# A change to a kernel

A Trainium2 kernel in raw Bass. Each change is traced through the code before it is run; then its result is given, and at the end why.

## The inputs

From the reference program:

~~~python
kernel_name = 'mk_seq_postln_d2_jaxref_r8_07a1cf'
~~~

The reference program's inputs, by name, type and shape:

~~~text
L0_attn_x: float32 [2, 1024, 128]
L0_attn_mask: bool [256, 256]
L0_attn_Wq: float32 [128, 128]
L0_attn_Wk: float32 [128, 128]
L0_attn_Wv: float32 [128, 128]
L0_attn_Wout: float32 [128, 128]
L0_ffn_wqkv: float32 [2, 128, 1536]
L0_ffn_q_scale: float32 [2, 64]
L0_ffn_k_scale: float32 [2, 64]
L0_ffn_wo: float32 [2, 512, 128]
L0_ffn_ln_g: float32 [2, 128]
L0_ffn_ln_b: float32 [2, 128]
L0_ffn_w1: float32 [2, 128, 682]
L0_ffn_b1: float32 [2, 682]
L0_ffn_w2: float32 [2, 341, 128]
L0_ffn_b2: float32 [2, 128]
L1_attn_Wq: float32 [2, 128, 128]
L1_attn_Wk: float32 [128, 128]
L1_attn_Wv: float32 [128, 128]
L1_attn_Wo: float32 [128, 256]
L1_ffn_gate_w: float32 [128, 8]
L1_ffn_fc_w: float32 [8, 128, 512]
L1_ffn_proj_w: float32 [8, 512, 128]
~~~

## The kernel

This version passes the check below. Parts that the changes do not touch are left out, as marked.

~~~python
import concourse.bass as bass
from concourse import mybir
from contextlib import ExitStack
F32 = mybir.dt.float32
BF16 = mybir.dt.bfloat16
ALU = mybir.AluOpType
ACTF = mybir.ActivationFunctionType
AXX = mybir.AxisListType.X
P = 128
D = 128
NB = 2
SEQ = 1024
TPB = SEQ // P
NT = NB * TPB
BANK = 512
# ... lines 16 to 18 left out
H0, DH0 = 16, 8
GH = 4
NG = H0 // GH
# ... lines 22 to 28 stand in the diff
WIN = 64
# ... lines 30 to 35 stand in the diff
NE, FF, TOPK = 8, 4 * D, 2
# ... lines 37 to 43 stand in the diff
class Queue:
    when = {}
    latest = 0.0
    def __init__(self, sems, cost):
        self.items, self.reached, self.sems, self.cost, self.clock = [], {}, sems, cost, 0.0
    def __call__(self, method, *args, after=(), sem=None, by=1, **kw):
# ... lines 50 to 53 left out
        Queue.latest = self.clock + tail
        self.items.append((method, args, kw, (sem, by)))
        if sem is None:
            return None
        self.sems[sem].count += by
        Queue.when[sem, self.sems[sem].count] = Queue.latest
        return sem, self.sems[sem].count
# ... lines 61 to 65 left out
    def play(self, eng):
        for method, a, kw, last in self.items:
            if method is None:
                eng.wait_ge(self.sems[a].handle, kw)
            else:
                ins = method(*a, **kw)
                if last[0] is not None:
                    ins.then_inc(self.sems[last[0]].handle, last[1])
# ... lines 74 to 78 left out
def pe_cost(method, args):
    out, stationary = args[0], args[1]
    n = columns(out)
    if method.__name__ == "transpose":
# ... lines 83 to 89 stand in the diff
    return 0.84 * columns(args[0]) + 150, 100.0
def pool_cost(method, args):
    return (2900.0 if ALU.pow in args else 2.1 * columns(args[0]) + 60), 100.0
# ... lines 93 to 96 left out
        self.bufs = bufs
        self.free = [[] for _ in bufs]
# ... lines 99 to 102 left out
    def get(self):
        while not self.order:
            yield
        return self.take()
    def give(self, i, *after):
        self.free[i] = list(after)
        self.order.append(i)
def need(ready, key):
    while key not in ready:
        yield
    return ready[key]
def interleave(lanes):
    state = [dict(todo=list(pieces), width=width, live=[]) for pieces, width in lanes]
    now, order = 0.0, 0
    stuck = set()
    while True:
        for st in state:
            while st["todo"] and len(st["live"]) < st["width"]:
                order += 1
                st["live"].append([now, order, st["todo"].pop(0)])
        live = [(p, st) for st in state for p in st["live"]]
        if not live:
            return
        free = [(p, st) for p, st in live if p[1] not in stuck]
        assert free, "nothing can go on"
        piece, st = min(free, key=lambda ps: (ps[0][0] + AGE * st_index(ps), ps[0][1]))
        now = max(now, piece[0])
        Queue.latest = -1.0
        try:
            ready = next(piece[2])
        except StopIteration:
            st["live"].remove(piece)
            stuck.clear()
            continue
        if Queue.latest < 0 and ready is None:
            stuck.add(piece[1])
        else:
            stuck.clear()
            piece[0] = max(piece[0], Queue.latest if ready is None else ready)
# ... lines 142 to 145 left out
def program(nc, T):
    ctx = ExitStack()
    with ctx:
        names = {}
        def sb(name, shape, dt=F32):
            return ctx.enter_context(nc.sbuf_tensor(name, shape, dt))
# ... lines 152 to 155 left out
        sems = Sems()
        PE, DV, AC, GP, SP = (Queue(sems, cost) for cost in (pe_cost, dve_cost, act_cost, pool_cost, dma_cost))
        mm, tr = nc.tensor.matmul, nc.tensor.transpose
        vec, act, gps, sync = nc.vector, nc.scalar, nc.gpsimd, nc.sync
        banks = Ring([ctx.enter_context(nc.psum_tensor(f"bank{i}", [P, BANK], F32)) for i in range(8)])
# ... lines 161 to 167 stand in the diff
        xin = sb("xin", [P, NT, D])
        def load(dst, src, sem):
            return SP(sync.dma_start, dst, src, sem=sem, by=16)
        ld_x = load(x[:, :, :], T["x"].rearrange("b (t p) d -> p (b t) d", p=P), "ld_x")
# ... lines 172 to 181 left out
        ld_const = load(lower[:, :, :], T["c_lower"], "ld_const")
        stat = Ring([sb(f"stat{i}", [P, 10]) for i in range(8)])
        minus_half = sb("minus_half", [P, 2 * H1])
        mh_ready = GP(gps.memset, minus_half[:, :], -0.5, sem="minus_half")
        x_ready = {t: ld_x for t in range(NT)}
        def transposed(t, dst, after, sem):
            i, bank, free = yield from banks.get()
            done = PE(tr, bank[:, 0:P], x[:, t, :], ident[:, :], after=[x_ready[t], ld_id, *free], sem="pe_xT")
            done = AC(act.copy, dst, bank[:, 0:P], after=[done, *after], sem=sem)
            banks.give(i, done)
            return done
        def deviation(src, after, st):
            d = DV(vec.bn_stats, st[:, 0:6], src, after=after, sem="ln_stat")
# ... lines 195 to 197 left out
            return read, GP(gps.tensor_tensor, st[:, 8:9], st[:, 9:10], minus_half[:, 0:1], ALU.pow,
                            after=[d, mh_ready], sem="ln_rstd")
        def layer_norm(t, done):
            si, st, free = yield from stat.get()
            _, r = deviation(x[:, t, :], [done, *free], st)
# ... lines 203 to 207 left out
        def stage_out():
            for b in range(NB):
                ts = slice(b * TPB, (b + 1) * TPB)
                o = SP(sync.dma_start, T["out"][b].rearrange("(t p) d -> p t d", p=P), x[:, ts, :],
                       after=[x_ready[t] for t in range(b * TPB, (b + 1) * TPB)], sem="store", by=16)
            SP.wait(o)
        def done_all():
            return [(name, s.count) for name, s in sems.items() if s.count]
# ... lines 216 to 230 stand in the diff
            m = PE(mm, bank[:, P:2 * P], zt[:, :], wout0[:, :], start=True, stop=True, after=[e], sem="a_out")
            zT.give(zi, m)
            d = DV(vec.scalar_tensor_tensor, x[:, t, :], x[:, t, :], 2.0, bank[:, P:2 * P], ALU.mult,
                   ALU.add, after=[m], sem="a_res")
            banks.give(i, d)
            yield
            yield from layer_norm(t, d)
            tile_done[-1, t] = True
        local_weights = ExitStack()
        def lw(name, shape, dt=F32):
            return local_weights.enter_context(nc.sbuf_tensor(name, shape, dt))
        wqkv = [lw(f"b_wqkv{l}", [P, 3 * INNER]) for l in range(DEPTH)]
        wo = [lw(f"b_wo{l}", [P, INNER // P, D]) for l in range(DEPTH)]
        w1 = [lw(f"b_w1{l}", [P, 2 * HID]) for l in range(DEPTH)]
        w2 = [lw(f"b_w2{l}", [HCH, 3, D]) for l in range(DEPTH)]
# ... lines 246 to 283 stand in the diff
            def rb(name, shape, dt=F32):
                return region.enter_context(nc.sbuf_tensor(name, shape, dt))
            xT = rb("a_xT", [P, SEQ])
            parts = [rb(f"a_parts{j}", [P, SPLIT, SEQ], BF16) for j in range(2)]
# ... lines 288 to 294 stand in the diff
            QT = BANK // P
            mx = [rb(f"a_mx{i}", [P, 2, GH * QT]) for i in range(2)]
            nmax = rb("a_nmax", [P, GH * QT])
# ... lines 298 to 309 stand in the diff
            xT_free = []
            def project(b):
                nonlocal parts_free, xT_free
                ts = range(b * TPB, (b + 1) * TPB)
# ... lines 314 to 317 left out
                for j in range(2):
                    for half in range(SEQ // BANK):
                        i, bank, free = (yield from banks.get())
                        cols = slice(half * BANK, (half + 1) * BANK)
                        m = PE(mm, bank[:, :], wqkv0[:, j, :], xT[:, cols], start=True, stop=True,
                               after=[xt, ld_w0, *free], sem="a_qk")
                        d = DV(vec.tensor_copy, parts[j][:, 0, cols], bank[:, :], after=[m, *parts_free], sem="a_split")
                        d = DV(vec.tensor_tensor, rest[:, half, :], bank[:, :], parts[j][:, 0, cols], ALU.subtract,
                               after=[d], sem="a_split")
                        banks.give(i, d)
                        d = DV(vec.tensor_copy, parts[j][:, 1, cols], rest[:, half, :], after=[d], sem="a_split")
# ... lines 329 to 335 stand in the diff
                    i, bank, free = (yield from banks.get())
                    m = PE(mm, bank[:, 0:D], xT[:, j * P:(j + 1) * P], wqkv0[:, 2, :], start=True, stop=True,
                           after=[xt, ld_w0, *free], sem="a_v")
                    v_ready[t] = AC(act.copy, vaug[b][:, j, :, 0:DH0],
                                    bank[:, 0:D].rearrange("p (h d) -> p h d", h=H0), after=[m, vz[b]], sem="a_vcopy")
                    banks.give(i, v_ready[t])
                    yield
                xT_free = [m]
# ... lines 344 to 363 stand in the diff
                nonlocal mrow_free, m_free
                u = g // (NG // 2)
                mxb = mx[part]
                yield from need(gathered, (b, u))
                hu = (g * GH) % UH
                for hh in range(GH):
# ... lines 370 to 377 stand in the diff
                            banks.give(i, d)
                            yield PE.clock
                n = DV(vec.tensor_tensor, nmax[:, :], mxb[:, 0, :], mxb[:, 1, :], ALU.max, after=[d, *mrow_free],
                       sem="a_max2")
                i, bank, free = yield from banks.get()
                m = PE(tr, bank[0:GH * QT, 0:P], nmax[:, :], ident[:, :], after=[n, *free], sem="a_maxT")
                mrow_free = [m]
                d = DV(vec.tensor_scalar, mrest[:, :], bank[0:GH * QT, 0:P], -1.0, None, ALU.mult, after=[m],
                       sem="a_mneg")
                banks.give(i, d)
                d = DV(vec.tensor_copy, mpart[:, 0, :], mrest[:, :], after=[d, *m_free], sem="a_msplit")
                d = DV(vec.tensor_tensor, mrest[:, :], mrest[:, :], mpart[:, 0, :], ALU.subtract, after=[d],
                       sem="a_msplit")
                d = DV(vec.tensor_copy, mpart[:, 1, :], mrest[:, :], after=[d], sem="a_msplit")
# ... lines 392 to 398 stand in the diff
                m_free = [r]
                yield
            oT_free = []
            def attend(b, g, half):
                nonlocal oT_free
                u = g // (NG // 2)
                scale = 1.0 / float(DH0) ** 0.5
# ... lines 406 to 418 left out
                for kt in range(TPB):
                    tiles = []
# ... lines 421 to 429 stand in the diff
                        banks.give(i, e)
                        tiles.append((pi, pbuf, e))
# ... lines 432 to 437 left out
                e = AC(act.copy, oT[:, :], obank[:, :], after=[m, *oT_free], sem="a_oT")
# ... lines 439 to 441 left out
                for q in range(QT):
                    m = PE(tr, bank[:, q * P:(q + 1) * P], oT[:, q * P:(q + 1) * P], ident[:, :], after=[e, *free],
# ... lines 444 to 459 stand in the diff
                if g % (NG // 2) == NG // 2 - 1 and half == 1:
                    aug_free[b, u] = [("a_sT", sems["a_sT"].count), ("a_smax", sems["a_smax"].count)]
            units = [(b, g, half) for b in range(NB) for g in range(NG) for half in range(2)]
            def prepare(b):
                yield from project(b)
                for u in range(2):
# ... lines 466 to 477 stand in the diff
            hTa = [rb(f"b_hTa{b}", [P, SEQ + 1]) for b in range(NB)]
            hTf = [rb(f"b_hTf{b}", [P, SEQ + 1]) for b in range(NB)]
            ring = lambda name, shape, n: Ring([rb(f"{name}{i}", shape) for i in range(n)])
            sq = ring("b_sq", [P, INNER], 2)
            t1 = ring("b_t1", [P, INNER], 2)
            t2 = ring("b_t2", [P, INNER], 2)
# ... lines 484 to 494 stand in the diff
            nn = ring("f_n", [P, D], 3)
            nT = ring("f_nT", [P, P], 3)
            gl = ring("f_g", [HCH, 3, P], 3)
            uT = ring("f_u", [HCH, 3, P], 3)
# ... lines 499 to 508 stand in the diff
                j = t % TPB
                i, bank, free = yield from banks.get()
                m = PE(tr, bank[:, 0:P], x[:, t, :], ident[:, :], after=[x_ready[t], *free], sem="pe_xT")
                half = D // 2
                AC(act.copy, hT[0:half, j * P:(j + 1) * P], bank[0:half, 0:P], after=[m, b_zero, *free_of], sem="b_hT")
                h = AC(act.copy, hT[half:P, j * P + 1:(j + 1) * P + 1], bank[half:P, 0:P], sem="b_hT")
# ... lines 515 to 517 left out
            def local_layer(b, l, j):
                t = b * TPB + j
                yield from need(tile_done, (l - 1, t))
                if l == 0:
                    kept[t] = GP(gps.tensor_copy, xin[:, t, :], x[:, t, :], after=[x_ready[t]], sem="b_keep")
# ... lines 523 to 531 left out
                for part in range(2):
# ... lines 533 to 535 left out
                    qi, s, qfree = yield from sq.get()
                    a = AC(act.square, s[:, :], bank[:, :], after=[m, *qfree], sem="b_sq")
                    v = bank[:, :].rearrange("p (h d) -> p h d", h=H1)
                    half = DH1 // 2
# ... lines 540 to 543 left out
                    DV(vec.tensor_tensor, a1[:, :].rearrange("p (h d) -> p h d", h=H1), v, table(0, 0, DH1),
                       ALU.mult, after=[a, tables[l], *free1], sem="b_rot")
# ... lines 546 to 551 left out
                    d = DV(vec.reduce_sum, sst[:, part * H1:(part + 1) * H1],
                           s[:, :].rearrange("p (h d) -> p h d", h=H1), AXX, after=[a, *sfree], sem="b_ss")
# ... lines 554 to 560 left out
                d = GP(gps.tensor_tensor, sst[:, :], sst[:, :], minus_half[:, :], ALU.pow, after=[d, mh_ready],
                       sem="b_rn")
                i, bank, free = yield from banks.get()
# ... lines 564 to 685 stand in the diff
                           sem="b_oTT")
                oo.give(oi, m)
                ci, ot, cfree = yield from ooT.get()
                e = AC(act.copy, ot[:, :, :].rearrange("p c t -> p (c t)"), bank[:, :], after=[m, *cfree], sem="b_oT")
# ... lines 690 to 706 left out
                xb = GP(gps.tensor_tensor, x[:, t, :], x[:, t, :], b2b[l][:, :], ALU.add,
                        after=[("pe_xT", sems["pe_xT"].count), x_ready[t], ld_b2b[l]], sem="f_b2")
# ... lines 709 to 713 left out
                _, r_ = deviation(bank[:, 0:P], [m, *sfree], st)
                yield
                ni, nb_, nfree = yield from nn.get()
# ... lines 717 to 724 left out
                ni, nt, nfree = yield from nT.get()
                n_ = DV(vec.tensor_scalar, nt[:, :], bank[:, 0:P], ln[l][:, 0:1], ln[l][:, 1:2], ALU.mult, ALU.add,
# ... lines 727 to 730 left out
                for c in range(3):
                    n = HIDC[c]
                    lo = HID + c * HCH
# ... lines 734 to 736 left out
                for c in range(3):
                    n = HIDC[c]
                    lo = c * HCH
# ... lines 740 to 743 left out
                for c in range(3):
                    n = HIDC[c]
                    a = AC(act.activation, gb[0:n, c, :], gbank[0:n, c * P:(c + 1) * P], ACTF.Gelu,
                           bias=b1[l][0:n, 3 + c:4 + c], scale=1.0, after=[m, *gfree], sem="f_gelu")
# ... lines 748 to 750 left out
                for c in range(3):
                    n = HIDC[c]
                    d = DV(vec.scalar_tensor_tensor, u[0:n, c, :], abank[0:n, c * P:(c + 1) * P], b1[l][0:n, c:c + 1],
                           gb[0:n, c, :], ALU.add, ALU.mult, after=[ma, a, *ufree], sem="f_u")
# ... lines 755 to 767 left out
                if l == DEPTH - 1:
                    d = DV(vec.tensor_tensor, x[:, t, :], x[:, t, :], xin[:, t, :], ALU.add, after=[x_ready[t], kept[t]],
# ... lines 770 to 776 stand in the diff
        region = ExitStack()
        with region:
# ... lines 779 to 798 left out
            for b in range(NB):
                c_one = GP(gps.memset, vc[b][:, :, HS:HS + 1], 1.0, sem="c_one")
            qk_done, vc_done, res = {}, {}, {}
            def rope(b, j):
                t = b * TPB + j
                xi, xt, xfree = yield from xTc.get()
# ... lines 805 to 815 left out
                       ALU.mult, after=[m, vc_done[t], ld_rope, *f1], sem="c_rot")
# ... lines 817 to 819 left out
                           after=f2, sem="c_rot")
# ... lines 821 to 1001 left out
        SP.wait(*done_all())
        block = ctx.enter_context(nc.Block())
        @block.sync
        def _(eng):
            SP.play(eng)
        @block.tensor
        def _(eng):
            PE.play(eng)
        @block.vector
        def _(eng):
            DV.play(eng)
        @block.scalar
        def _(eng):
            AC.play(eng)
        @block.gpsimd
        def _(eng):
            GP.play(eng)
_NAMES = {"x": "L0_attn_x", "Wq": "L0_attn_Wq", "Wk": "L0_attn_Wk", "Wv": "L0_attn_Wv", "Wout": "L0_attn_Wout",
          "wqkv": "L0_ffn_wqkv", "q_scale": "L0_ffn_q_scale", "k_scale": "L0_ffn_k_scale", "wo": "L0_ffn_wo",
          "ln_g": "L0_ffn_ln_g", "ln_b": "L0_ffn_ln_b", "w1": "L0_ffn_w1", "b1": "L0_ffn_b1", "w2": "L0_ffn_w2",
          "b2": "L0_ffn_b2", "gate_w": "L1_ffn_gate_w", "fc_w": "L1_ffn_fc_w", "proj_w": "L1_ffn_proj_w"}
def constants():
# ... lines 1024 to 1035 stand in the diff
    c["c_lower"] = np.broadcast_to((e[None, :] < e[:, None]).astype(f), (P, NE, NE)).copy()
    half = np.arange(0, DH1, 2, dtype=f)
    inv = (f(1.0) / f(10000.0) ** (half / f(DH1))).astype(f)
# ... lines 1039 to 1063 left out
def kernel(**inputs):
# ... lines 1065 to 1070 left out
    T = {k[3:]: nc.dram_tensor(k, v.shape, mybir.dt.from_np(v.dtype), kind="ExternalInput").ap()
         for k, v in arrays.items()}
    T["out"] = nc.dram_tensor("out", (NB, SEQ, D), F32, kind="ExternalOutput").ap()
    program(nc, T)
    return launch(nc, [arrays], core_ids=[0]).results[0]["out"]
~~~

## The check

Each version is built for the chip and then run in the instruction-level simulator with its race detector on. The run must end, and the outputs must be finite and agree with the reference within bounds. A version can fail by a data race, a semaphore race, a deadlock, NaN or inf, wrong values, a read of memory that it has not written, or a refusal by the build. The simulator fills memory that was never written with NaN and refuses most reads of bytes that still belong to an earlier tile.

## Change 1, to the kernel above

~~~diff
--- before.py
+++ after.py
@@ -22,7 +22,9 @@
 STRIP = 32
 SPLIT = 3
 QK_ROWS = SPLIT * SPLIT * DH0
-AUG = QK_ROWS + SPLIT
+PAD_ROWS = -(-QK_ROWS // STRIP) * STRIP
+AUG = PAD_ROWS + SPLIT
+LEAD = 44
 DEPTH = 2
 H1, DH1 = 8, 64
 INNER = H1 * DH1
@@ -30,6 +32,8 @@
 HID = int(D * 4 * 2 / 3)
 HCH = -(-HID // 3)
 HIDC = [min(HCH, HID - c * HCH) for c in range(3)]
+BLK = WIN
+SPAN = WIN + BLK
 KEYS = WIN + P
 QK_SCALE = 8.0
 NKV, HS = 2, 128
@@ -37,7 +41,8 @@
 FCH = FF // P
 CHUNK = 512
 WIDTH = 3
-AGE = 1000.0
+KTN, VAN, PPN, PTN = 4, 4, 6, 5
+AGE = 300.0
 class Sem:
     def __init__(self, handle):
         self.handle, self.count = handle, 0
@@ -83,7 +88,11 @@
         return n / 1.2, 230.0
     if stationary.dtype == BF16:
         return n / 2.4 + 3, 230.0
-    return (n / 0.6 / 3.6 if out.shape[0] <= STRIP else max(n, 128) / 0.6) + 3, 230.0
+    if out.shape[0] <= STRIP:
+        return n / 0.6 / 3.6, 230.0
+    if out.shape[0] == BLK:
+        return (134.0 if n == SPAN else 77.0), 230.0
+    return max(n, 128) / 0.6 + 3, 230.0
 def dve_cost(method, args):
     return 1.04 * max(columns(a) for a in args[:2] if hasattr(a, "shape")) + 70, 100.0
 def act_cost(method, args):
@@ -161,7 +170,7 @@
         ident = sb("ident", [P, P])
         identb = sb("identb", [P, P], BF16)
         ones_row = sb("ones_row", [1, P])
-        local_mask = sb("local_mask", [P, 2, 2, KEYS], BF16)
+        local_mask = sb("local_mask", [P, 2, H1 // 2, SPAN], BF16)
         causal_mask = sb("causal_mask", [P, P], BF16)
         lower = sb("lower", [P, NE, NE])
         x = sb("x", [P, NT, D])
@@ -216,15 +225,14 @@
         def fence(tokens):
             for q in (SP, GP, PE, DV, AC):
                 q.wait(*tokens)
-        z = sb("a_z", [P, TPB, D])
+        z = xin
         zT = Ring([sb(f"a_zT{i}", [P, P]) for i in range(2)])
+        nmax_ready = {}
         z_ready, tile_done = {}, {}
-        z_free = {}
         def output_tile(t):
             b, j = divmod(t, TPB)
             i, bank, free = yield from banks.get()
-            m = PE(tr, bank[:, 0:P], z[:, j, :], ident[:, :], after=[z_ready[b], *free], sem="a_zTT")
-            z_free[b] = [m]
+            m = PE(tr, bank[:, 0:P], z[:, t, :], ident[:, :], after=[z_ready[b], *free], sem="a_zTT")
             zi, zt, zfree = yield from zT.get()
             e = AC(act.copy, zt[:, :], bank[:, 0:P], after=[m, *zfree], sem="a_zT")
             yield
@@ -246,38 +254,40 @@
         b1 = [lw(f"b_b1{l}", [HCH, 6]) for l in range(DEPTH)]
         ln = [lw(f"b_ln{l}", [P, 2]) for l in range(DEPTH)]
         scales = [lw(f"b_scales{l}", [P, 2, DH1]) for l in range(DEPTH)]
-        ld_w = []
-        for l in range(DEPTH):
-            s = f"ld_layer{l}"
-            load(wqkv[l][:, :], T["wqkv"][l], s)
-            for j, n in enumerate(("q_scale", "k_scale")):
-                load(scales[l][:, j, :], T[n][l:l + 1, :].to_broadcast([P, DH1]), s)
-            load(wo[l][:, :, :], T["wo"][l].rearrange("(c p) d -> p c d", p=P), s)
-            load(w1[l][:, :], T["w1"][l], s)
-            for c in range(3):
-                n = HIDC[c]
-                load(w2[l][0:n, c, :], T["w2"][l][c * HCH:c * HCH + n, :], s)
-                for j in range(2):
-                    lo = j * HID + c * HCH
-                    load(b1[l][0:n, 3 * j + c:3 * j + c + 1],
-                         T["b1"][l:l + 1, lo:lo + n].rearrange("a n -> n a"), s)
-            load(ln[l][:, 0:1], T["ln_g"][l:l + 1, :].rearrange("a n -> n a"), s)
-            ld_w.append(load(ln[l][:, 1:2], T["ln_b"][l:l + 1, :].rearrange("a n -> n a"), s))
         rot = [lw(f"b_rot{l}", [P, 4, TPB, DH1]) for l in range(DEPTH)]
         b2b = [lw(f"b_b2b{l}", [P, D]) for l in range(DEPTH)]
-        tables = []
-        for l in range(DEPTH):
-            tab_in = load(rot[l][:, :, :, :], T["c_rot"], f"ld_rot{l}")
-            load(b2b[l][:, :], T["b2"][l:l + 1, :].to_broadcast([P, D]), f"ld_b2b{l}")
-            half = DH1 // 2
-            for j in range(2):
-                c, s, g = 2 * j, 2 * j + 1, scales[l][:, j, :]
-                for tab, lo, src in ((c, 0, g[:, 0:half]), (c, half, g[:, half:]), (s, 0, g[:, half:]),
-                                     (s, half, g[:, 0:half])):
-                    d = DV(vec.tensor_tensor, rot[l][:, tab, :, lo:lo + half], rot[l][:, tab, :, lo:lo + half],
-                           src.unsqueeze(1).to_broadcast([P, TPB, half]), ALU.mult,
-                           after=[tab_in, ld_w[l]], sem="b_fold")
-            tables.append(d)
+        ld_w, tables = [], []
+        def load_layers():
+            yield from need(nmax_ready, (0, 0, 0))
+            for l in range(DEPTH):
+                s = f"ld_layer{l}"
+                load(wqkv[l][:, :], T["wqkv"][l], s)
+                for j, n in enumerate(("q_scale", "k_scale")):
+                    load(scales[l][:, j, :], T[n][l:l + 1, :].to_broadcast([P, DH1]), s)
+                load(wo[l][:, :, :], T["wo"][l].rearrange("(c p) d -> p c d", p=P), s)
+                load(w1[l][:, :], T["w1"][l], s)
+                for c in range(3):
+                    n = HIDC[c]
+                    load(w2[l][0:n, c, :], T["w2"][l][c * HCH:c * HCH + n, :], s)
+                    for j in range(2):
+                        lo = j * HID + c * HCH
+                        load(b1[l][0:n, 3 * j + c:3 * j + c + 1],
+                             T["b1"][l:l + 1, lo:lo + n].rearrange("a n -> n a"), s)
+                load(ln[l][:, 0:1], T["ln_g"][l:l + 1, :].rearrange("a n -> n a"), s)
+                ld_w.append(load(ln[l][:, 1:2], T["ln_b"][l:l + 1, :].rearrange("a n -> n a"), s))
+            for l in range(DEPTH):
+                tab_in = load(rot[l][:, :, :, :], T["c_rot"], f"ld_rot{l}")
+                load(b2b[l][:, :], T["b2"][l:l + 1, :].to_broadcast([P, D]), f"ld_b2b{l}")
+                half = DH1 // 2
+                for j in range(2):
+                    c, s, g = 2 * j, 2 * j + 1, scales[l][:, j, :]
+                    for tab, lo, src in ((c, 0, g[:, 0:half]), (c, half, g[:, half:]), (s, 0, g[:, half:]),
+                                         (s, half, g[:, 0:half])):
+                        d = GP(gps.tensor_tensor, rot[l][:, tab, :, lo:lo + half], rot[l][:, tab, :, lo:lo + half],
+                               src.unsqueeze(1).to_broadcast([P, TPB, half]), ALU.mult,
+                               after=[tab_in, ld_w[l]], sem="b_fold")
+                tables.append(d)
+                yield
         ld_b2b = [(f"ld_b2b{l}", 16) for l in range(DEPTH)]
         region = ExitStack()
         with region:
@@ -288,7 +298,8 @@
             rest = rb("a_rest", [P, 2, BANK])
             UH = H0 // 2
             HALVES = SEQ // BANK
-            aug = [[rb(f"a_aug{u}{j}", [AUG, HALVES, UH, BANK], BF16) for j in range(2)] for u in range(2)]
+            augq = [rb(f"a_augq{u}", [AUG, HALVES, UH, BANK], BF16) for u in range(2)]
+            augk = [rb(f"a_augk{u}", [AUG, UH, SEQ], BF16) for u in range(2)]
             vaug = [rb(f"a_v{b}", [P, TPB, H0, STRIP]) for b in range(NB)]
             probs = Ring([rb(f"a_p{i}", [P, BANK]) for i in range(9)])
             oT = rb("a_oT", [P, BANK])
@@ -298,12 +309,18 @@
             mrest = rb("a_mrest", [GH * QT, P])
             mpart = rb("a_mpart", [GH * QT, SPLIT, P], BF16)
             rden = rb("a_rden", [P, QT, GH])
-            scratch = [nc.dram_tensor(f"a_scratch{j}", [NB, SPLIT, P, SEQ], BF16).ap() for j in range(2)]
-            vz = [GP(gps.memset, vaug[b][:, :, :, :], 0.0, sem="vaug_zero") for b in range(NB)]
-            vz = [GP(gps.memset, vaug[b][:, :, :, DH0:DH0 + 1], 1.0, after=[vz[b]], sem="vaug_one")
-                  for b in range(NB)]
+            scratch = [nc.dram_tensor(f"a_scratch{j}", [NB, P, SPLIT, SEQ], BF16).ap() for j in range(2)]
+            strip = slice(PAD_ROWS - STRIP, PAD_ROWS)
+            vz, pad_zero, ones = [], [], []
+            last = mh_ready
             for u in range(2):
-                ld_ones = load(aug[u][1][QK_ROWS:AUG, :, :, :], T["c_augones"], "ld_augones")
+                k0 = DV(vec.memset, augk[u][strip, :, :], 0.0, sem="pad_zero_k")
+                ones.append(DV(vec.memset, augk[u][PAD_ROWS:AUG, :, :], 1.0, sem="pad_ones"))
+                last = GP(gps.memset, augq[u][strip, :, :, :], 0.0, after=[last], sem="pad_zero_q")
+                pad_zero.append([last, k0])
+                vz.append(GP(gps.memset, vaug[u][:, :, :, :], 0.0, after=[last], sem="vaug_zero"))
+                vz[u] = GP(gps.memset, vaug[u][:, :, :, DH0:DH0 + 1], 1.0, after=[vz[u]], sem="vaug_one")
+                last = vz[u]
             v_ready, sc_ready = {}, {}
             scratch_free = {}
             parts_free = []
@@ -329,7 +346,7 @@
                         d = DV(vec.tensor_tensor, parts[j][:, 2, cols], rest[:, half, :], parts[j][:, 1, cols],
                                ALU.subtract, after=[d], sem="a_split")
                         yield
-                    sc_ready[b, j] = SP(sync.dma_start, scratch[j][b].rearrange("s p t -> p s t"), parts[j][:, :, :],
+                    sc_ready[b, j] = SP(sync.dma_start, scratch[j][b], parts[j][:, :, :],
                                         after=[d], sem=f"scratch{b}{j}", by=16)
                 parts_free = [sc_ready[b, 0], sc_ready[b, 1]]
                 for j, t in enumerate(ts):
@@ -344,20 +361,27 @@
             aug_ready, gathered = {}, {}
             aug_free = {}
             def gather(b, u):
-                for j in range(2):
-                    for a in range(SPLIT):
-                        for c in range(SPLIT):
-                            row = (a * SPLIT + c) * DH0
-                            src = scratch[j][b, (a, c)[j], u * UH * DH0:(u + 1) * UH * DH0, :]
-                            for half in range(HALVES):
-                                cols = slice(half * BANK, (half + 1) * BANK)
-                                aug_ready[b, u] = SP(sync.dma_start, aug[u][j][row:row + DH0, half, :, :],
-                                                     src[:, cols].rearrange("(h d) t -> d h t", d=DH0),
-                                                     after=[sc_ready[b, j], *aug_free.get((b - 1, u), [])],
-                                                     sem=f"gather{b}{u}", by=16)
+                rows = SPLIT * DH0
+                free = [*pad_zero[u], *aug_free.get((b - 1, u), [])]
+                heads = slice(u * UH * DH0, (u + 1) * UH * DH0)
+                src_q = scratch[0][b, heads].rearrange("(h d) s t -> (d s) h t", d=DH0)
+                src_k = scratch[1][b, heads].rearrange("(h d) s t -> (d s) h t", d=DH0)
+                for i in range(SPLIT):
+                    for half in range(HALVES):
+                        SP(sync.dma_start, augq[u][i * rows:(i + 1) * rows, half, :, :],
+                           src_q[:, :, half * BANK:(half + 1) * BANK], after=[sc_ready[b, 0], *free],
+                           sem=f"gather{b}{u}", by=16)
+                for i in range(SPLIT):
+                    if i == 0:
+                        moves = [(slice(0, rows), slice(0, rows))]
+                    else:
+                        moves = [(slice(i * rows + s, (i + 1) * rows, SPLIT), slice((s + i) % SPLIT, rows, SPLIT))
+                                 for s in range(SPLIT)]
+                    for dst, src in moves:
+                        aug_ready[b, u] = SP(sync.dma_start, augk[u][dst, :, :], src_k[src, :, :],
+                                             after=[sc_ready[b, 1], *free], sem=f"gather{b}{u}", by=16)
                 gathered[b, u] = True
                 yield
-            nmax_ready = {}
             mrow_free = []
             m_free = []
             def maxima(b, g, part):
@@ -370,8 +394,8 @@
                     for qt in range(QT):
                         for half in range(HALVES):
                             i, bank, free = yield from banks.get()
-                            m = PE(mm, bank[:, :], aug[u][0][0:QK_ROWS, part, hu + hh, qt * P:(qt + 1) * P],
-                                   aug[u][1][0:QK_ROWS, half, hu + hh, :], start=True, stop=True,
+                            m = PE(mm, bank[:, :], augq[u][0:PAD_ROWS, part, hu + hh, qt * P:(qt + 1) * P],
+                                   augk[u][0:PAD_ROWS, hu + hh, half * BANK:(half + 1) * BANK], start=True, stop=True,
                                    after=[aug_ready[b, u], *free], sem="a_smax")
                             c = hh * QT + qt
                             d = DV(vec.reduce_max, mxb[:, half, c:c + 1], bank[:, :], AXX, after=[m], sem="a_max")
@@ -392,7 +416,7 @@
                 d = DV(vec.tensor_tensor, mpart[:, 2, :], mrest[:, :], mpart[:, 1, :], ALU.subtract, after=[d],
                        sem="a_msplit")
                 for s in range(SPLIT):
-                    dst = aug[u][0][QK_ROWS + s:QK_ROWS + s + 1, part, hu:hu + GH, :]
+                    dst = augq[u][PAD_ROWS + s:PAD_ROWS + s + 1, part, hu:hu + GH, :]
                     r = SP(sync.dma_start, dst.rearrange("a h (t q) -> a (h t) q", q=P), mpart[:, s, :],
                            after=[d], sem=f"mrows{b}{g}{part}", by=16)
                 nmax_ready[b, g, part] = r
@@ -421,9 +445,9 @@
                     for hh in range(GH):
                         hu = (g * GH + hh) % UH
                         i, bank, free = yield from banks.get()
-                        m = PE(mm, bank[:, :], aug[u][1][:, kt // QT, hu, kt % QT * P:(kt % QT + 1) * P],
-                               aug[u][0][:, half, hu, :], start=True, stop=True,
-                               after=[nmax_ready[b, g, half], ld_ones, *free], sem="a_sT")
+                        m = PE(mm, bank[:, :], augk[u][:, hu, kt * P:(kt + 1) * P],
+                               augq[u][:, half, hu, :], start=True, stop=True,
+                               after=[nmax_ready[b, g, half], ones[u], *free], sem="a_sT")
                         pi, pbuf, pfree = yield from probs.get()
                         e = AC(act.activation, pbuf[:, :], bank[:, :], ACTF.Exp, scale=scale, after=[m, *pfree],
                                sem="a_exp")
@@ -444,16 +468,14 @@
                            sem="a_oTT")
                 oT_free = [m]
                 yield
-                if b:
-                    yield from need(tile_done, (-1, b * TPB - 1))
                 o = bank[:, :].rearrange("p (q h c) -> p q h c", q=QT, h=GH)
                 d = DV(vec.reciprocal, rden[:, :, :], o[:, :, :, DH0], after=[m], sem="a_rden")
-                zz = z[:, half * QT:(half + 1) * QT, g * STRIP:(g + 1) * STRIP]
+                zz = z[:, b * TPB + half * QT:b * TPB + (half + 1) * QT, g * STRIP:(g + 1) * STRIP]
                 zz = zz.rearrange("p q (h c) -> p q h c", h=GH)
                 for q in range(QT):
                     d = DV(vec.tensor_tensor, zz[:, q], o[:, q, :, 0:DH0],
                            rden[:, q, :].unsqueeze(2).to_broadcast([P, GH, DH0]), ALU.mult,
-                           after=[d, *z_free.get(b - 1, [])], sem="a_z")
+                           after=[d], sem="a_z")
                 banks.give(i, d)
                 if (g, half) == (NG - 1, 1):
                     z_ready[b] = d
@@ -466,12 +488,23 @@
                     if b:
                         yield from need(aug_free, (b - 1, u))
                     yield from gather(b, u)
-            def outputs(b):
+            def outputs(b, j):
                 yield from need(z_ready, b)
-                for j in range(TPB):
-                    yield from output_tile(b * TPB + j)
-            interleave([([prepare(b) for b in range(NB)], 1), ([maxima(*u) for u in units], 1),
-                        ([attend(*u) for u in units], 1), ([outputs(0)], 1)])
+                yield from output_tile(b * TPB + j)
+            def units_in_step():
+                done = [0, 0]
+                todo = [(p for u in units for p in maxima(*u)), (p for u in units for p in attend(*u))]
+                live = [True, True]
+                while any(live):
+                    lane = 0 if live[0] and (done[0] <= done[1] + LEAD or not live[1]) else 1
+                    ready = next(todo[lane], "end")
+                    if ready == "end":
+                        live[lane] = False
+                        continue
+                    done[lane] += Queue.latest >= 0
+                    yield ready
+            interleave([([prepare(b) for b in range(NB)], 1), ([units_in_step()], 1), ([load_layers()], 1),
+                        ([outputs(0, j) for j in range(TPB)], 2)])
             fence(done_all())
         region = ExitStack()
         with region:
@@ -484,11 +517,12 @@
             ss = ring("b_ss", [P, 2 * H1], 6)
             rq = ring("b_r", [P, 2, INNER], 3)
             qT = ring("b_qT", [P, H1 // 2, P], 4)
-            kT = [ring(f"b_kT{b}_", [P, H1 // 2, P], 4) for b in range(NB)]
-            vv = [ring(f"b_vv{b}_", [P, H1, DH1 + 1], 5) for b in range(NB)]
-            pp = ring("b_p", [P, 2, 2 * P], 6)
-            pT = ring("b_pT", [P, 2, 2, P], 9)
-            mxl = ring("b_mx", [P, 4], 6)
+            kT = [ring(f"b_kT{b}_", [P, H1 // 2, KEYS], KTN) for b in range(NB)]
+            vv = ring("b_vv", [P, H1, DH1 + 1], 5)
+            va = [ring(f"b_va{b}_", [P, H1, DH1 + 1], VAN) for b in range(NB)]
+            pp = ring("b_p", [P, H1 // 2, SPAN], PPN)
+            pT = ring("b_pT", [P, H1 // 2, P], PTN)
+            mxl = ring("b_mx", [P, H1], 6)
             rdl = ring("b_rd", [P, H1], 4)
             oo = ring("b_o", [P, INNER], 2)
             ooT = ring("b_oT", [P, INNER // P, P], 2)
@@ -499,10 +533,13 @@
             for b in range(NB):
                 GP(gps.memset, hTa[b][:, 0:1], 0.0, sem="b_zero")
                 GP(gps.memset, hTf[b][:, 0:1], 0.0, sem="b_zero")
-                for v in vv[b].bufs:
+                for v in va[b].bufs:
+                    win_zero = DV(vec.memset, v[0:WIN, :, 0:DH1], 0.0, sem="b_win_zero")
                     GP(gps.memset, v[:, :, DH1:DH1 + 1], 1.0, sem="b_zero")
-            for p in pp.bufs:
-                b_zero = GP(gps.memset, p[:, :, 0:WIN], 0.0, sem="b_zero")
+                for k in kT[b].bufs:
+                    GP(gps.memset, k[:, :, 0:WIN], 0.0, sem="b_zero")
+            for v in vv.bufs:
+                b_zero = GP(gps.memset, v[:, :, DH1:DH1 + 1], 1.0, sem="b_zero")
             hTa_free, hTf_free, hTa_done, hTf_done, kept = {}, {}, {}, {}, {}
             k_tile, v_tile = {}, {}
             def shifted(t, hT, free_of):
@@ -564,122 +601,123 @@
                 m = PE(mm, bank[:, :], hTa[b][:, j * P:(j + 1) * P], wqkv[l][:, 2 * INNER:], start=True, stop=True,
                        after=free, sem="b_qkv")
                 hTa_free[b, l, j] = m
-                vi, vb, vfree = yield from vv[b].get()
-                e = AC(act.copy, vb[:, :, 0:DH1], bank[:, :].rearrange("p (h d) -> p h d", h=H1),
-                       after=[m, b_zero, *vfree], sem="b_v")
-                banks.give(i, e)
-                v_tile[b, l, j] = (vi, vb, e)
-                yield
+                vi, vb, vfree = yield from vv.get()
+                v_done = AC(act.copy, vb[:, :, 0:DH1], bank[:, :].rearrange("p (h d) -> p h d", h=H1),
+                            after=[m, b_zero, *vfree], sem="b_v")
+                banks.give(i, v_done)
+                yield
+                if j == 0:
+                    v_tile[b, l, j] = (yield from va[b].get())
+                    k_tile[b, l, j] = (yield from kT[b].get())
+                vai, vab, vafree = yield from need(v_tile, (b, l, j))
+                va_done = DV(vec.tensor_copy, vab[P - BLK:, :, 0:DH1], vb[0:BLK, :, 0:DH1],
+                             after=[v_done, b_zero, win_zero, *vafree], sem="b_va")
+                if j < TPB - 1:
+                    n_, nb_, nfree = yield from va[b].get()
+                    nd = DV(vec.tensor_copy, nb_[0:WIN, :, 0:DH1], vb[P - WIN:, :, 0:DH1],
+                            after=[v_done, b_zero, win_zero, *nfree], sem="b_va")
+                    v_tile[b, l, j + 1] = (n_, nb_, [*nfree, nd])
                 rv = r[:, :, :].rearrange("p a (h d) -> p (a h) d", h=H1)
                 d = DV(vec.tensor_tensor, rv, rv, sst[:, :].unsqueeze(2).to_broadcast([P, 2 * H1, DH1]),
                        ALU.mult, after=[d, g], sem="b_scale")
                 ss.give(si, d)
                 yield
-                ki, kb, kfree = yield from kT[b].get()
+                ki, kb, kfree = yield from need(k_tile, (b, l, j))
                 qi, qb, qfree = yield from qT.get()
+                if j < TPB - 1:
+                    nki, nkb, nkfree = yield from kT[b].get()
                 for part in range(2):
                     i, bank, free = yield from banks.get()
                     for c in range(INNER // P):
                         m = PE(tr, bank[:, c * P:(c + 1) * P], r[:, part, c * P:(c + 1) * P], ident[:, :],
                                after=[d, *free], sem="b_qkT")
-                    e = AC(act.copy, (qb, kb)[part][:, :, :], bank[:, :].rearrange("p (c t) -> p c t", t=P),
-                           after=[m, *(qfree, kfree)[part]], sem="b_qkTc")
-                    banks.give(i, e)
+                    turned = bank[:, :].rearrange("p (c t) -> p c t", t=P)
+                    e = AC(act.copy, (qb[:, :, :], kb[:, :, WIN:])[part], turned,
+                           after=[m, b_zero, *(qfree, kfree)[part]], sem="b_qkTc")
+                    if part and j < TPB - 1:
+                        e2 = AC(act.copy, nkb[:, :, 0:WIN], turned[:, :, P - WIN:], after=[b_zero, *nkfree],
+                                sem="b_qkTc")
+                        k_tile[b, l, j + 1] = (nki, nkb, [*nkfree, e2])
+                        banks.give(i, e2)
+                    else:
+                        banks.give(i, e)
                     yield
                 rq.give(ri, m)
-                k_tile[b, l, j] = (ki, kb, e)
-                if j:
-                    pki, pkb, pke = yield from need(k_tile, (b, l, j - 1))
-                    pvi, pvb, pve = yield from need(v_tile, (b, l, j - 1))
-                pts = {}
-                last = None
-                for grp in range(2):
-                    b0 = yield from banks.get()
-                    b1_ = yield from banks.get()
-                    held = (b0, b1_)
-                    xi, mxb, mfree = yield from mxl.get()
-                    for i, bank, free in held:
-                        PE(mm, bank[:, 0:2 * KEYS], identb[:, :],
-                           local_mask[:, 0 if j else 1, :, :].rearrange("p a k -> p (a k)"), start=True, stop=False,
-                           after=[ld_const, *free])
-                    for p2 in range(2):
-                        p = 2 * grp + p2
-                        if j:
-                            for hp in range(2):
-                                rows = slice(hp * DH1, (hp + 1) * DH1)
-                                PE(mm, held[hp][1][:, p2 * KEYS:p2 * KEYS + WIN], qb[rows, p, :],
-                                   pkb[rows, p, P - WIN:], start=False, stop=False, after=[e, pke])
-                        for hp in range(2):
-                            rows = slice(hp * DH1, (hp + 1) * DH1)
-                            m = PE(mm, held[hp][1][:, p2 * KEYS + WIN:(p2 + 1) * KEYS], qb[rows, p, :], kb[rows, p, :],
-                                   start=False, stop=(p2 == 1), after=[e], sem="b_s")
-                            if p2:
-                                d = DV(vec.reduce_max, mxb[:, 2 * hp:2 * hp + 2],
-                                       held[hp][1][:, 0:2 * KEYS].rearrange("p (a k) -> p a k", a=2), AXX,
-                                       after=[m, *mfree], sem="b_max")
-                    d = DV(vec.tensor_scalar, mxb[:, :], mxb[:, :], -QK_SCALE, None, ALU.mult, after=[d],
-                           sem="b_nmax")
-                    yield
-                    for p2 in range(2):
-                        p = 2 * grp + p2
-                        pi, pb, pfree = yield from pp.get()
-                        for hp in range(2):
-                            i, bank, _ = held[hp]
-                            x_ = AC(act.activation, pb[:, hp, WIN:], bank[:, p2 * KEYS:(p2 + 1) * KEYS], ACTF.Exp,
-                                    bias=mxb[:, 2 * hp + p2:2 * hp + p2 + 1], scale=QK_SCALE,
-                                    after=[d, b_zero, *pfree], sem="b_exp")
-                            if p2:
-                                banks.give(i, x_)
-                        if p2:
-                            mxl.give(xi, x_)
-                        yield
-                        i, bank, free = yield from banks.get()
-                        for k in range(4):
-                            m = PE(tr, bank[:, k * P:(k + 1) * P], pb[:, k // 2, (k % 2) * P:(k % 2 + 1) * P],
-                                   ident[:, :], after=[x_, *free], sem="b_pT")
-                        pp.give(pi, m)
-                        ti, pt, tfree = yield from pT.get()
-                        dst = pt[:, :, :, :].rearrange("p a c q -> p (a c q)")
-                        if p % 2:
-                            c = AC(act.copy, dst, bank[:, :], after=[m, *tfree], sem="b_pTa")
-                        else:
-                            c = DV(vec.tensor_copy, dst, bank[:, :], after=[m, *tfree], sem="b_pTd")
-                        banks.give(i, c)
-                        pts[p] = (ti, pt, c)
-                        yield
-                qT.give(qi, ("b_s", sems["b_s"].count))
-                if j:
-                    kT[b].give(pki, ("b_s", sems["b_s"].count))
-                if j == TPB - 1:
-                    kT[b].give(ki, ("b_s", sems["b_s"].count))
+                held = []
+                for hp in range(2):
+                    held.append((yield from banks.get()))
+                xi, mxb, mfree = yield from mxl.get()
+                for i, bank, free in held:
+                    PE(mm, bank[:, :], identb[:, :],
+                       local_mask[:, 0 if j else 1, :, :].rearrange("p a k -> p (a k)"), start=True, stop=False,
+                       after=[ld_const, *free])
+                for p in range(H1 // 2):
+                    for hp in range(2):
+                        rows = slice(hp * DH1, (hp + 1) * DH1)
+                        for n in range(P // BLK):
+                            m = PE(mm, held[hp][1][n * BLK:(n + 1) * BLK, p * SPAN:(p + 1) * SPAN],
+                                   qb[rows, p, n * BLK:(n + 1) * BLK], kb[rows, p, n * BLK:n * BLK + SPAN],
+                                   start=False, stop=(p == H1 // 2 - 1), after=[e, *kfree], sem="b_s")
+                qT.give(qi, m)
+                kT[b].give(ki, m)
+                yield
+                for hp in range(2):
+                    d = DV(vec.reduce_max, mxb[:, hp * 4:(hp + 1) * 4],
+                           held[hp][1][:, :].rearrange("p (a k) -> p a k", k=SPAN), AXX, after=[m, *mfree],
+                           sem="b_max")
+                d = DV(vec.tensor_scalar, mxb[:, :], mxb[:, :], -QK_SCALE, None, ALU.mult, after=[d],
+                       sem="b_nmax")
+                yield
+                pbs = []
+                for hp in range(2):
+                    pi, pb, pfree = yield from pp.get()
+                    i, bank, _ = held[hp]
+                    for p in range(H1 // 2):
+                        x_ = AC(act.activation, pb[:, p, :], bank[:, p * SPAN:(p + 1) * SPAN], ACTF.Exp,
+                                bias=mxb[:, 4 * hp + p:4 * hp + p + 1], scale=QK_SCALE, after=[d, *pfree],
+                                sem="b_exp")
+                    banks.give(i, x_)
+                    pbs.append((pi, pb, x_))
+                    yield
+                mxl.give(xi, x_)
+                pts = []
+                for hp, (pi, pb, x_) in enumerate(pbs):
+                    i, bank, free = yield from banks.get()
+                    for p in range(H1 // 2):
+                        m = PE(tr, bank[:, p * P:(p + 1) * P], pb[:, p, :], ident[:, :], after=[x_, *free],
+                               sem="b_pT")
+                    pp.give(pi, m)
+                    yield
+                    ti, pt, tfree = yield from pT.get()
+                    dst = pt[:, :, :].rearrange("p a q -> p (a q)")
+                    if hp:
+                        c = AC(act.copy, dst, bank[:, :], after=[m, *tfree], sem="b_pTa")
+                    else:
+                        c = DV(vec.tensor_copy, dst, bank[:, :], after=[m, *tfree], sem="b_pTd")
+                    banks.give(i, c)
+                    pts.append((ti, pt, c))
+                    yield
                 rdi, rd, rdfree = yield from rdl.get()
                 oi, o, ofree = yield from oo.get()
-                for q in range(2):
+                for hp, (ti, pt, c) in enumerate(pts):
                     i, bank, free = yield from banks.get()
-                    for h4 in range(4):
-                        h_ = 4 * q + h4
-                        ti, pt, c = pts[h_ // 2]
-                        out = bank[:, h4 * (DH1 + 1):(h4 + 1) * (DH1 + 1)]
-                        vi, vb, ve = v_tile[b, l, j]
-                        if j:
-                            PE(mm, out, pt[P - WIN:, h_ % 2, 0, :], pvb[P - WIN:, h_, :], start=True, stop=False,
-                               after=[c, pve, *free])
-                        m = PE(mm, out, pt[:, h_ % 2, 1, :], vb[:, h_, :], start=(j == 0), stop=True,
-                               after=[c, ve, *free], sem="b_o")
-                        if h_ % 2:
-                            pT.give(ti, m)
+                    for p in range(H1 // 2):
+                        for n, v in enumerate((vab, vb)):
+                            m = PE(mm, bank[n * BLK:(n + 1) * BLK, p * (DH1 + 1):(p + 1) * (DH1 + 1)],
+                                   pt[:, p, n * BLK:(n + 1) * BLK], v[:, 2 * p + hp, :], start=True, stop=True,
+                                   after=[c, v_done, va_done, *vafree, *free], sem="b_o")
+                    pT.give(ti, m)
+                    yield
                     bv = bank[:, 0:4 * (DH1 + 1)].rearrange("p (h d) -> p h d", h=4)
-                    d = DV(vec.reciprocal, rd[:, 4 * q:4 * q + 4], bv[:, :, DH1], after=[m, *rdfree], sem="b_rden")
-                    d = DV(vec.tensor_tensor, o[:, 4 * q * DH1:4 * (q + 1) * DH1].rearrange("p (h d) -> p h d", h=4),
-                           bv[:, :, 0:DH1], rd[:, 4 * q:4 * q + 4].unsqueeze(2).to_broadcast([P, 4, DH1]), ALU.mult,
+                    d = DV(vec.reciprocal, rd[:, 4 * hp:4 * hp + 4], bv[:, :, DH1], after=[m, *rdfree], sem="b_rden")
+                    d = DV(vec.tensor_tensor, o[:, :].rearrange("p (a b d) -> p a b d", b=2, d=DH1)[:, :, hp, :],
+                           bv[:, :, 0:DH1], rd[:, 4 * hp:4 * hp + 4].unsqueeze(2).to_broadcast([P, 4, DH1]), ALU.mult,
                            after=[d, *ofree], sem="b_on")
                     banks.give(i, d)
                     yield
                 rdl.give(rdi, d)
-                if j:
-                    vv[b].give(pvi, m)
-                if j == TPB - 1:
-                    vv[b].give(vi, m)
+                vv.give(vi, m)
+                va[b].give(vai, m)
                 i, bank, free = yield from banks.get()
                 for c in range(INNER // P):
                     m = PE(tr, bank[:, c * P:(c + 1) * P], o[:, c * P:(c + 1) * P], ident[:, :], after=[d, *free],
@@ -770,7 +808,7 @@
                            sem="b_add")
                     yield from layer_norm(t, d)
                 tile_done[l, t] = True
-            interleave([([outputs(NB - 1)], 1)] +
+            interleave([([outputs(NB - 1, j) for j in range(TPB)], 3)] +
                        [([local_layer(b, l, j) for l in range(DEPTH) for j in range(TPB)], WIDTH)
                         for b in range(NB)])
         local_weights.close()
@@ -1024,12 +1062,11 @@
     import numpy as np
     bf16 = mybir.dt.np(BF16)
     f = np.float32
-    c = {"c_ident": np.eye(P, dtype=f), "c_identb": np.eye(P).astype(bf16), "c_ones": np.ones((1, P), f),
-         "c_augones": np.ones((SPLIT, SEQ // BANK, H0 // 2, BANK)).astype(bf16)}
-    q, k = np.arange(P)[:, None], np.arange(KEYS)[None, :] - WIN
+    c = {"c_ident": np.eye(P, dtype=f), "c_identb": np.eye(P).astype(bf16), "c_ones": np.ones((1, P), f)}
+    q, k = np.arange(P)[:, None], np.arange(SPAN)[None, :] + np.arange(P)[:, None] // BLK * BLK - WIN
     seen = (k <= q) & (k >= q - WIN)
     both = np.stack([np.where(seen, 0.0, LOCAL_NEG), np.where(seen & (k >= 0), 0.0, LOCAL_NEG)], 1)
-    c["c_local"] = np.repeat(both[:, :, None, :], 2, 2).astype(bf16)
+    c["c_local"] = np.repeat(both[:, :, None, :], H1 // 2, 2).astype(bf16)
     kk = np.arange(P)[None, :]
     c["c_causal"] = np.where(kk <= q, 0.0, NEG).astype(bf16)
     e = np.arange(NE)
~~~

### Trace

1. Hunks in order.
 - Constants: PAD_ROWS = 96 (QK_ROWS = 3·3·8 = 72), AUG = 99, LEAD 44, BLK 64, SPAN 128, ring sizes KTN/VAN/PPN/PTN, AGE, `pe_cost`.
 - `local_mask` becomes [P,2,4,128].
 - `z = xin`, so the `a_z` buffer and `z_free` go.
 - Layer loads move into a lane `load_layers`; the rotary fold moves from DV to GP.
 - `aug` splits into `augq`/`augk` with a zeroed strip and ones set by memset; scratch is [NB,P,SPLIT,SEQ].
 - `gather`, `maxima` and `attend` are re-indexed; `units_in_step` joins two lanes.
 - Local attention: kT carries 192 keys, `va` is new, one score bank per head half, new PV matmuls.
 - Outputs become one piece per tile; the mask constant is rebuilt.

2. Are all rows of the padded contraction written? `strip` is rows 64..95, zeroed in `augk` by DV and in `augq` by GP. The gather DMAs write rows 0..71 with `free = [*pad_zero[u], ...]`, so the overlap 64..71 is ordered and 72..95 stay zero. `maxima` reads 0..95 after `aug_ready`, which comes after those DMAs and so after both memsets. `attend` reads 99 rows: `augk` 96..98 through `ones[u]`, `augq` 96..98 through `nmax_ready`. Partition starts 64 and 96 are quadrant starts. Every row has a writer.

3. Does the pairing of split parts still give nine products? `augq` block i holds row d·3+s. `augk` block 0 copies the same order. Block 1 writes 24+s step 3 (8 rows) from (s+1)%3 step 3 (8 rows), and block 2 from (s+2)%3. The pairs are (s,s), (s,s+1), (s,s+2): all nine, once each. In "(d s)", d steps 3·SEQ and s steps SEQ, which merges into one stride. The partition step of 3 sits in dim 0 of a DMA, where the Trainium skill's DMA page takes the partition from.

4. Gather semaphore: 6 q moves and 1+3+3 k moves share `gather{b}{u}`, 13·16 = 208. The token kept is the last, so the wait is for the full count; no intermediate value is waited on. For b = 1, `aug_free` carries the `a_sT` and `a_smax` counts, so overwrites follow both kinds of reads. The later mrows DMA follows through maxima.

5. Does `z = xin` clash with `kept[t]`? Attention writes all of xin: NG·STRIP = 128 columns, tiles b·8+half·4.., q 0..3. `output_tile` transposes z[:, t] on PE, then AC, PE, DV and `layer_norm` set `x_ready[t]`. `kept[t]` waits `x_ready[t]`, so its write follows the PE read through that chain. The dropped `need(tile_done, (-1, b*TPB-1))` guarded a shared z; b = 1 now has its own eight tiles, so nothing is lost.

6. `load_layers` fills `ld_w` and `tables` in the first interleave, which returns only when every lane is finished; `local_layer` reads them in the second. Folds write disjoint halves in place, all on GP, SBUF operands only. `ld_b2b` names and counts match.

7. Can `units_in_step` lock up? A maxima unit makes 32 + 1 counted steps. Lane 1 is chosen once done[0] > done[1]+44, and attend k needs about 33(k+1) maxima steps. So attend needs roughly 33 or more counted steps per unit, and not many above 40, or maxima would sit on `gathered` for b = 1. The attend loop has 8·4 score tiles, but its yields lie in left-out lines. With one per score tile it is about 34 or 35: unit 8 of maxima then starts near done[1] = 219, past four units, so `aug_free[0,0]` exists; unit 12 starts near 351, past eight. The printed lines do not settle it; the risk remains.

8. Mask and scores. Row q has keys (q//64)·64 + 0..127 − 64, and the window q−64..q fits. Matmul n reads `kb[rows, p, n*64 : n*64+128]`; n = 1 ends at 192 = KEYS. The mask matmul starts the whole 512-column bank and all score matmuls accumulate. The score matmuls of each bank come from only one 64-row half `hp`, so two 64-row tiles do not meet in it; n selects different quadrants. `m` is the last `b_s`, and reduce_max writes columns 4·hp..4·hp+3, matching the bias.

9. Is kb[:, :, 0:64] written? For j = 0 GP zeroes every kT buffer under `b_zero`, and `e` waits `b_zero`. At layer 1 stale but finite keys are masked. For j > 0 `e2` of the preceding tile fills it and `kfree` includes `e2`. The bank is given on `e2`, later on the AC queue and the same semaphore as `e`.

10. V. n = 0 uses `vab`: rows 0..63 preceding keys, rows 64..127 = vb[0:64]. n = 1 uses `vb`. Both ones columns come from GP, and rows 0..63 at j = 0 of layer 0 are zeroed under `win_zero`. The copies shift partitions 0→64 and 64→0; the starts are quadrant-aligned, and the DVE pages count channels from each instruction's start partition.

11. Is `vb` returned too early? `vv.give(vi, m)` names a `b_o` matmul, which waits `va_done` but not `nd`, and `nd` also reads vb. PE also waits `c` of hp = 0, a DV copy issued after `nd`; VectorE is strict FIFO by the PSUM page, so its completion follows the read by `nd`. This rests on in-order DV completion. It is the thinnest link, though several reductions lie between.

12. PV output: heads 2p+hp, columns p·65, 260 of 512. Every matmul has start and stop and nothing accumulates, so clearing bits costs no data. The result goes to view (a b d)[:, :, hp], head 2a+hp. Correct.

13. Ring deadlock. Three live tiles per batch hold at most their own buffer plus the next: 4 = KTN = VAN. `vv` has 5 for six tiles; two overtaking tiles per batch hold 4, leaving one for a lagging tile. pp (6) and pT (5) are taken two per tile one after the other, so a stall needs every live tile between its two gets. With the staggered chain on `k_tile` that is unlikely, not excluded.

14. Space: kT +8192, vv/va +6240, pT −8192, mxl +96, mask +512, z −4096: about +2.7 KiB in region B. The total cannot be formed.

15. Weighing: arithmetic, initialisation and ordering close. What remains is a lane lock in step 7 or 13, and the FIFO-based reuse of `vb`. The riskiest new access is the reuse of `vb` after `nd`, closed by `after=[c, v_done, va_done, ...]` with `c` behind `nd` on DV. The forecast is a pass, with deadlock as the likeliest alternative.

Verdict before the run: it passes the check (chance of passing: 75 in 100).

### Result

The version passed the check.

## Why change 1 passed

A near version failed with a data race:

~~~text
RaceCondition: Serialization hazard (Pool instruction with Q7 core 4 writing SBUF partitions 64-79 then Pool instruction with Q7 core 0 writing SBUF partitions 64-79): the earlier instruction is Pool instruction #5 and engine Pool is only synchronized with Pool instructions through #4 when the current instruction issues; two Q7 cores both reading, or both writing, the same 16 SBUF partitions at the same time can corrupt data and hang the Pool engine (seen on trn2 hardware). Make the Pool engine wait for the earlier instruction's completion before it issues the current one.
Earlier instruction:
[cut]
~~~

From that version to this one (the hunks that bear on the fault; 2 others are left out):

~~~diff
--- before.py
+++ after.py
@@ -313,11 +313,13 @@
             strip = slice(PAD_ROWS - STRIP, PAD_ROWS)
             vz, pad_zero, ones = [], [], []
+            last = mh_ready
             for u in range(2):
-                q = (DV, vec) if u == 0 else (GP, gps)
-                pad_zero.append([GP(gps.memset, augq[u][strip, :, :, :], 0.0, sem="pad_zero"),
-                                 q[0](q[1].memset, augk[u][strip, :, :], 0.0, sem=f"pad_zero{u}")])
-                ones.append(q[0](q[1].memset, augk[u][PAD_ROWS:AUG, :, :], 1.0, sem=f"ones{u}"))
-                vz.append(GP(gps.memset, vaug[u][:, :, :, :], 0.0, sem="vaug_zero"))
+                k0 = DV(vec.memset, augk[u][strip, :, :], 0.0, sem="pad_zero_k")
+                ones.append(DV(vec.memset, augk[u][PAD_ROWS:AUG, :, :], 1.0, sem="pad_ones"))
+                last = GP(gps.memset, augq[u][strip, :, :, :], 0.0, after=[last], sem="pad_zero_q")
+                pad_zero.append([last, k0])
+                vz.append(GP(gps.memset, vaug[u][:, :, :, :], 0.0, after=[last], sem="vaug_zero"))
                 vz[u] = GP(gps.memset, vaug[u][:, :, :, DH0:DH0 + 1], 1.0, after=[vz[u]], sem="vaug_one")
+                last = vz[u]
             v_ready, sc_ready = {}, {}
             scratch_free = {}
~~~

The easiest place to break is the pair of Pool memsets on `augq[u][strip, :, :, :]`, which start at partition 64. There core 0 writes partitions 64-79. In a Pool memset that starts at partition 0, such as `vaug[u]`, core 4 writes those same partitions. Nothing but a wait or an explicit drain holds one core back for another: the Trainium skill's GPSIMD page says consecutive Pool instructions are not a barrier between Q7 cores. The message supplies the deciding rule: two cores must not both write the same 16 partitions at once, even in different buffers.

The near version gave the strip memset no `after`. Its message has core 4 first and core 0 second, with the earlier instruction #5 and Pool synchronized only through #4. The print does not name the pair, and three pairs in the code have that core order with no wait between them. The first in queue order is the `minus_half` memset and then the strip memset for u = 0; the others are the `vaug_one` memset for u = 0, which itself waits for the `vaug_zero` memset, and then the strip memset for u = 1 on `augq` or the one on `augk`.

The passing version chains them. `last = mh_ready` orders the first strip after `minus_half`, `after=[last]` orders each strip and each `vaug_zero`, and `last = vz[u]` carries the order into u = 1. The `augk` memsets for u = 1 move to DV, where those for u = 0 already were, which leaves one Pool memset per u that starts at 64.

The trace in hindsight. The forecast was right, but no step reached the place that mattered. Step 2 closed the strip memsets on write-before-read and on "Partition starts 64 and 96 are quadrant starts"; it never set a Pool instruction beside its Pool neighbour.

Step 13 is false in "a stall needs every live tile between its two gets": pT has 5 buffers for six live tiles, so five tiles holding one each are enough. The pass shows that this lock did not occur in the run.

Step 7 rested on left-out yields in `attend`; the pass settles that LEAD = 44 does not lock here. The reuse doubt in step 11 raised no report in the simulator; the chip was not run.

To carry over. When a change adds a Pool memset that starts at a partition other than 0, list its Pool neighbours, map each one's cores from its start partition, and find a completion wait or an explicit drain wherever two different cores both write the same 16 partitions.
